# A change to a kernel

A Trainium2 kernel in raw Bass. Each change is traced through the code before it is run; then its result is given, and at the end why.

## The inputs

From the reference program:

~~~python
kernel_name = 'mk_flamingo_gated_d2_seqx_r8_b63ef2'
~~~

The reference program's inputs, by name, type and shape:

~~~text
x: float32 [8, 256, 256]
ctx_2048: float32 [8, 64, 256]
g_xattn: float32 [2]
g_ffn: float32 [2]
L0_xattn_Wq: float32 [256, 256]
L0_xattn_Wg: float32 [256, 256]
L0_xattn_bg: float32 [256]
L0_xattn_Wkv: float32 [512, 256]
L0_xattn_Wo: float32 [256, 256]
L0_ffn_router_w: float32 [8, 256]
L0_ffn_w_gate: float32 [8, 256, 176]
L0_ffn_w_up: float32 [8, 256, 176]
L0_ffn_w_down: float32 [8, 176, 256]
L0_ffn_sw_gate: float32 [256, 704]
L0_ffn_sw_up: float32 [256, 704]
L0_ffn_sw_down: float32 [704, 256]
L0_ffn_shared_gate_w: float32 [256]
L1_xattn_Wq: float32 [256, 256]
L1_xattn_bq: float32 [256]
L1_xattn_Wkv: float32 [256, 512]
L1_xattn_bkv: float32 [512]
L1_xattn_Wp: float32 [256, 256]
L1_xattn_bp: float32 [256]
L1_ffn_router_w: float32 [16, 256]
L1_ffn_gate_w: float32 [16, 176, 256]
L1_ffn_up_w: float32 [16, 176, 256]
L1_ffn_down_w: float32 [16, 256, 176]
L1_ffn_shared_gate_w: float32 [704, 256]
L1_ffn_shared_up_w: float32 [704, 256]
L1_ffn_shared_down_w: float32 [256, 704]
L1_ffn_se_gate_w: float32 [1, 256]
~~~

## The kernel

This version passes the check below. Parts that the changes do not touch are left out, as marked.

~~~python
from contextlib import ExitStack
import concourse.bass as bass
from concourse import mybir
F32 = mybir.dt.float32
F16 = mybir.dt.float16
I32 = mybir.dt.int32
U32 = mybir.dt.uint32
ACT = mybir.ActivationFunctionType
ALU = mybir.AluOpType
AX = mybir.AxisListType.X
P = 128
D = 256
# ... lines 13 to 23 left out
def gated_flamingo(nc, a, out):
    T = a["x"].shape[0]
    NT = T // P
# ... lines 27 to 40 left out
    TOPK = (2, 4)
    NG = tuple(((T * TOPK[l] + E[l] * (P - 1)) // P + 1) // 2 for l in range(2))
# ... lines 43 to 47 left out
    with ExitStack() as ctx:
# ... lines 49 to 121 left out
        bst2 = sb("bst2", [P, 2, 2, 16])
        tga = sb("tga", [P, 2])
        sgate = sb("sgate", [P, NT])
        best = sb("best", [P, NT, 8])
        expert_k = sb("expert_k", [P, NT, 8], U32)
        past_f = sb("past_f", [1, 2, 4])
        past_i = sb("past_i", [1, 2, 4], I32)
        past_seen = sb("past_seen", [1, 2, 4])
        texp = sb("texp", [1, max(NS)], I32)
        tile_e = sb("tile_e", [P, P], F16)
        texpf = sb("texpf", [P, max(NS)])
        phase = sem("phase")
        const_ready = sem("const_ready")
        ld_x = sem("ld_x"); ld_ctx = sem("ld_ctx"); ld_w0 = sem("ld_w0"); ld_w1 = sem("ld_w1")
        ld_small = sem("ld_small"); ld_rw = sem("ld_rw")
        hi_done = sem("hi_done"); lo_done = sem("lo_done")
        tg_ready = sem("tg_ready")
        stg_loaded = [sem(f"stg_loaded{i}") for i in range(4)]
        stg_split = [sem(f"stg_split{i}") for i in range(4)]
        shared_ready = [sem(f"shared_ready{l}") for l in range(2)]
        experts_ready = [sem(f"experts_ready{l}") for l in range(2)]
        shared_used = sem("shared_used"); experts_used = sem("experts_used")
        zeroed = [sem(f"zeroed{l}") for l in range(2)]
        stats_ready = sem("stats_ready"); rstd_ready = sem("rstd_ready")
        out_done = sem("out_done")
        block = ctx.enter_context(nc.Block())
        def steps(eng, total, unroll, lead, tail, fn):
            rounds = (total - lead - tail) // unroll
            for s in range(lead):
                fn(0, s)
            if rounds > 0:
                with eng.Fori(0, rounds) as i:
                    for s in range(unroll):
                        fn(i * unroll, lead + s)
            for s in range(lead + rounds * unroll, total):
                fn(0, s)
        def at_least(eng, s, base, n):
            if isinstance(base, int) and base + n <= 0:
                return
            assert isinstance(base, int) or n > 0, "a wait on a register's value has to be positive"
            if isinstance(s, Count):
                s, n = s.sem, n + s.start
            if isinstance(base, int):
                if base + n > 0:
                    eng.wait_ge(s, base + n)
            else:
                eng.wait_ge(s, base + n)
        def meet(eng, n):
            eng.drain().then_inc(phase, 1)
            eng.wait_ge(phase, 3 * n)
        brow32 = xnf[0:1, 0:3, :]
        w0f, w1f, ctxf = reg32[:, 0:2560], reg32[:, 2560:4608], reg32[:, 4608:5632]
        w0v = w0f.rearrange("p (c n) -> p c n", c=C)
        W0_PARTS = (slice(2 * D, 4 * D), slice(0, 2 * D), slice(4 * D, 5 * D))
        w1v = w1f.rearrange("p (c n) -> p c n", c=C)
        rwf = [reg32[:, 5632:5632 + C * 9], reg32[:, 5664:5664 + C * 17]]
        def inside(base, s, lo, hi):
            return not isinstance(base, int) or lo <= base + s < hi
        def bc(ap, n):
            return ap.unsqueeze(len(ap.shape)).broadcast_to(list(ap.shape) + [n])
        kv_ps = sem("kv_ps"); kv_parts = sem("kv_parts"); kv_k = sem("kv_k"); kv_kh = sem("kv_kh")
        kv_kl = sem("kv_kl"); sum_ps = sem("sum_ps"); sum_f = sem("sum_f"); sum_hi = sem("sum_hi")
        nm_ready = sem("nm_ready"); rows_ready = sem("rows_ready")
        a_xn = sem("a_xn"); a_xT = sem("a_xT"); a_xh = sem("a_xh"); a_xl = sem("a_xl"); a_qg = sem("a_qg")
        a_act = sem("a_act"); a_phi = sem("a_phi"); a_phih = sem("a_phih"); a_phil = sem("a_phil")
        a_nd = sem("a_nd"); a_og = sem("a_og"); a_ogT = sem("a_ogT"); a_ogh = sem("a_ogh")
        a_ogl = sem("a_ogl"); a_out = sem("a_out"); a_x = sem("a_x")
        la_e, la_r, la_phi, la_att, la_og = (low32[:, i] for i in range(5))
        la_t = (low32[:, 5], low32[:, 6])
        la_z = sm[:, 0:2, :]
        la_x = [(wkh[:, 2 * u], wkh[:, 2 * u + 1]) for u in range(2)]
        la_ph, la_pl, la_oh, la_ol = (wkh[:, 4 + i] for i in range(4))
        def stats(*tiles):
            nc.vector.drain()
            for n, t in enumerate(tiles):
                nc.vector.bn_stats(bst[:, n, :], x_sb[:, t, :])
            nc.vector.drain()
            for n, t in enumerate(tiles):
                nc.vector.bn_aggr(mv[:, t, :], bst[:, n, :])
        def stats_end(first, end):
# ... lines 202 to 208 stand in the diff
                for n, (i, j) in enumerate(HL):
                    last = nc.tensor.matmul(out_, lhs(i, c), rhs(j, c), start=(c == 0 and n == 0 and not begun),
                                            stop=(c == C - 1 and n == 2 and not more))
            return last
        def bias_row(out_, row):
            for h in range(2):
                last = nc.tensor.matmul(out_, ones_h[0:1, :], row[0:1, h, :], start=False, stop=(h == 1))
            return last
        KSH = SFULL + 1
        BLK = T // 512
        NSH = BLK * KSH
        HALF = KSH
        HR = 4
        def both(name, *first):
            s = sem(name)
            return Count(s, 0), Count(s, first[0])
        r_xn = both("r_xn", NT // 2)
        r_xT = both("r_xT", NT // 2)
        r_xh = both("r_xh", NT // 2)
        r_xl = both("r_xl", NT // 2)
        r_lg = both("r_lg", NT // 2)
        r_lgc = both("r_lgc", NT // 2)
        r_xd = both("r_xd", NT // 2)
        r_nm = both("r_nm", 1)
        r_shift = both("r_shift", 1)
        r_exp = both("r_exp", 1)
        r_sel = both("r_sel", 1)
        r_wd = both("r_wd", 1)
        r_count = both("r_count", 1)
        r_past = both("r_past", 1)
        r_texp = both("r_texp", 1)
        r_slots = both("r_slots", 1)
        r_rows = both("r_rows", TOPK[0])
        r_list = both("r_list", 1)
        r_numbers = both("r_numbers", 1)
        r_ids = both("r_ids", 1)
        r_place = both("r_place", 1)
        r_tiles = both("r_tiles", 1)
        stored = both("stored", 16 * (NT // 2))
        wstored = both("wstored", 32)
        s_gu = both("s_gu", NSH)
        s_silu = both("s_silu", NSH)
        s_h = both("s_h", NSH)
        s_hh = both("s_hh", NSH)
        s_hl = both("s_hl", NSH)
        s_d = both("s_d", NSH)
        s_accr = both("s_accr", BLK)
        e_xT = both("e_xT", NG[0])
        e_xh = both("e_xh", NG[0])
        e_xl = both("e_xl", NG[0])
        e_gu = both("e_gu", NG[0])
        e_silu = both("e_silu", NG[0])
        e_h = both("e_h", NG[0])
        e_hT = both("e_hT", NG[0])
        e_hh = both("e_hh", NG[0])
        e_hl = both("e_hl", NG[0])
        e_d = both("e_d", NG[0])
        e_y = both("e_y", NG[0])
        XR = 4
        CR = 4
        e_ld = list(zip(*(both(f"e_ld{u}", 32 * len(range(u, NG[0], XR))) for u in range(XR))))
        e_st = list(zip(*(both(f"e_st{u}", 16 * len(range(u, NG[0], 2))) for u in range(2))))
        c_ld, sum_ld = (list(w) for w in zip(*(both(f"c_ld{r}", 16 * TOPK[0] * NT // CR) for r in range(CR))))
        sum_ld += [Count(sem(f"sum_ld{r}"), 0) for r in range(CR, NT // 2)]
        high_ld = [Count(s.sem, s.start + 32 * len(range(u, NG[1], XR))) for u, s in enumerate(e_ld[1])]
        c_used = both("c_used", NT)
        xnf_flat = xnf[:, :, :].rearrange("p t d -> p (t d)")
        xg = [xnf_flat[:, 0:2 * XR * PK[l]].rearrange("p (r d) -> p r d", d=PK[l]) for l in range(2)]
        onehot_r = xnf_flat.bitcast(F16).rearrange("p (k r t) -> p k r t", k=4, t=NT)
        onehot_c = [w0_as_f32.bitcast(F16)[:, 0:TOPK[l] * NT * NS[l]].rearrange("p (k j t) -> p k j t", k=TOPK[l], t=NT)
                    for l in range(2)]
        numbers = [w.rearrange("p (r t) -> p r t", t=NT) for w in
                   (region[:, half - 5120:half - 5120 + P * NT], ctxT[:, :, :, :].rearrange("p h c n -> p (h c n)"))]
        yb = [w0_as_f32[:, 512 * u:512 * (u + 1)] for u in range(2)]
        expert_of = [w0_as_f32[:, 1024:1024 + NS[l] * E[l]].rearrange("p (j e) -> p j e", e=E[l]) for l in range(2)]
        stg_flat = stg[:, :, :].rearrange("p s n -> p (s n)")
        wqp32 = wqp[:, :, :, :].rearrange("p h c n -> p (h c n)").bitcast(F32)
        yr = [xnf_flat[:, r * 2 * D:(r + 1) * 2 * D].rearrange("p (k d) -> p k d", d=D) for r in range(CR)]
        y_sum = [w[:, n * D:(n + 1) * D] for w, tiles in ((stg_flat, 8), (wqp32, 4), (xnf_flat[:, 12 * D:16 * D], 4))
                 for n in range(tiles)]
        y_high = [reg32[:, t * D:(t + 1) * D] for t in range(NT)]
# ... lines 290 to 513 left out
                rows_dve(dve, l, s - CHOICES - 3)
            elif s == LIST_STEP[l] - 1:
                tiles_dve(dve, l)
            elif s == LIST_STEP[l]:
                list_dve(dve, l)
        def route_part_pe(pe, l, s):
            k_ = TOPK[l]
            if s == CHOICES + 1:
                counts_pe(pe, l)
            elif s == CHOICES + 3:
                tiles_pe(pe, l)
            elif CHOICES + 4 <= s < CHOICES + 4 + k_:
                list_pe(pe, l, s - CHOICES - 4)
        def table_dma(sp, l):
            for j in range(NT // 2):
                at_least(sp, r_xn[l], 0, j + 1)
                at_least(sp, r_xd[l], 0, j + 1)
                sp.dma_start(token_rows(xw[l], 2 * j, 2, slice(0, D)), xnf[:, 2 * j:2 * j + 2, :]).then_inc(stored[l].sem, 16)
            at_least(sp, r_wd[l], 0, 1)
            for i in range(2):
                t = i * NT // 2
                sp.dma_start(token_rows(xw[l], t, NT // 2, slice(D, PK[l])), ex[:, t:t + NT // 2, 0:E[l]])\
                    .then_inc(wstored[l].sem, 16)
        def zero_fill(sp, l):
            sp.dma_start(xw[l][T // 2:T // 2 + P, :], zero[:, 0:PK[l]]).then_inc(zeroed[l], 16)
        ZERO_PARTS = 16
        def zero_slots(sp, n):
            tiles = NS[1] // ZERO_PARTS
            sp.dma_start(ys[1][n * tiles * P:(n + 1) * tiles * P, :].rearrange("(n p) d -> n p d", p=P),
                         xw[1][T // 2:T // 2 + P, 0:D].unsqueeze(0).broadcast_to([tiles, P, D])).then_inc(table_zeroed, 16)
        def rows_dma(sp, l):
            for g in range(NG[l]):
                at_least(sp, e_y[l], 0, g + 1)
                sp.dma_start(ys[l][2 * g * P:(2 * g + 2) * P, :].rearrange("(n p) d -> p n d", p=P),
                             yb[g % 2].rearrange("p (n d) -> p n d", n=2)).then_inc(e_st[l][g % 2].sem, 16)
                if l == 0 and g % 3 == 1 and g // 3 < LOOP_ITEMS:
                    load_item(sp, FIRST_ITEMS + 4 + g // 3)
        def out_dma(sp):
            for t in range(NT):
                at_least(sp, c_used[1], 0, t + 1)
                at_least(sp, s_accr[1], 0, t // 4 + 1)
                sp.dma_start(out.rearrange("(t p) d -> t p d", p=P)[t], x_sb[:, t, :]).then_inc(out_done, 16)
        def ffn_pool(pl, l):
            def gather(g):
                at_least(pl, e_h[l], 0, g + 1 - XR)
                for n in range(2):
                    nc.gpsimd.indirect_dma_start(xg[l][:, 2 * (g % XR) + n, :], None, xw[l][:, :],
                                                 bass.IndirectOffsetOnAxis(ap=ids[:, 2 * g + n:2 * g + n + 1], axis=0))\
                        .then_inc(e_ld[l][g % XR].sem, 16)
            if l == 0:
                split_items(pl, 0, FIRST_ITEMS)
            at_least(pl, r_ids[l], 0, 1)
            at_least(pl, stored[l], 0, 16 * (NT // 2))
            at_least(pl, wstored[l], 0, 32)
            pl.wait_ge(zeroed[l], 16)
            for g in range(NG[l]):
                gather(g)
                n = g - 2
                if l == 0 and n >= 0 and n // 3 < LOOP_ITEMS:
                    split_part(pl, FIRST_ITEMS + n // 3, n % 3)
        def needed_rows(pl, end):
            at_least(pl, r_place[1], 0, 1)
            pl.wait_ge(past_ready, 1)
            past = [nc.gpsimd.value_load(past_i[0:1, u, end:end + 1], min_val=0, max_val=8 * NG[1] - 16) for u in range(2)]
            for u in range(2):
                at_least(pl, e_st[1][u], past[u], 16)
                nc.gpsimd.tensor_tensor(past_seen[:, u, end:end + 1], mhalf[0:1, 0:1], mhalf[0:1, 0:1], ALU.add)
        def stored_rows(pl, l):
            at_least(pl, r_place[l], 0, 1)
            for u in range(2):
                at_least(pl, e_st[l][u], 0, 16 * len(range(u, NG[l], 2)))
        def gather_rows(pl, t):
            r = t % CR
            at_least(pl, c_used[0], 0, t + 1 - CR)
            for k in range(TOPK[0]):
                nc.gpsimd.indirect_dma_start(yr[r][:, k, :], None, ys[0][:, :],
                                             bass.IndirectOffsetOnAxis(ap=place[:, k, t:t + 1], axis=0))\
                    .then_inc(c_ld[r].sem, 16)
        def gather_tile(pl, place_, k, t, done, add=False):
            nc.gpsimd.indirect_dma_start(place_[t], None, ys[1][:, :],
# ... lines 594 to 600 stand in the diff
            if t % 2 == 0:
                at_least(pl, sum_ld[t // 2], 0, 32)
# ... lines 603 to 612 stand in the diff
            needed_rows(pl, 0)
            for t in range(ROWS_AHEAD):
                write_low(pl, t)
            needed_rows(pl, 1)
            for t in range(ROWS_AHEAD, NT):
                add_low(pl, t - ROWS_AHEAD)
                write_low(pl, t)
            needed_rows(pl, 2)
# ... lines 621 to 630 stand in the diff
            return 6 if l == 1 and s // KSH % 2 else 4
        def sums_ahead(l):
            return 2 if l == 1 else 1
        LOW_AT = P // 2
        DOWN_PARTS = ((P, 0, 0, 0), (P, 0, 0, 1), (P, 1, 0, 0), (LOW_AT + EREM, 0, 1, 0), (LOW_AT + EREM, 0, 1, 1))
        def ffn_pe(pe, l):
            def shared_gate_up(s):
                u, k, b = s % 2, s % KSH, s // KSH
                at_least(pe, s_h[l], 0, s - 1)
                for h in range(2 if k < SFULL else 1):
                    last = mm3(PS[:, 2 * u + h, :], lambda i, c: sgu[:, i, c, (2 * k + h) * P:(2 * k + h + 1) * P],
                               lambda j, c: xnT[:, j, c, b * 512:(b + 1) * 512])
                last.then_inc(s_gu[l].sem, 1)
            def shared_down(s):
                k, v = s % KSH, s % HR
                at_least(pe, s_hl[l], 0, s + 1)
                if k == 0:
                    at_least(pe, s_accr[l], 0, s // KSH + 1 - sums_ahead(l))
                first = shared_sums(l, s)
                for i in range(4):
                    for n, (h, j) in enumerate(HL if k < SFULL else HL[:2]):
                        last = nc.tensor.matmul(PS[:, first + i // 2, i % 2 * D:(i % 2 + 1) * D],
                                                wkh[:, HR * h + v, i * P:(i + 1) * P],
                                                sdn[:, j, k, :], start=(k == 0 and n == 0 and i % 2 == 0),
                                                stop=(k == KSH - 1 and n == 1), skip_group_check=True)
                last.then_inc(s_d[l].sem, 1)
            at_least(pe, r_lgc[l], 0, NT // 2)
            pe.wait_ge(shared_ready[l], 1)
            for s in range(FIRST_STEPS[l]):
                route_part_pe(pe, l, s)
                if s < HALF:
                    shared_gate_up(s)
                if 2 <= s < HALF + 2:
                    shared_down(s - 2)
            pe.wait_ge(experts_ready[l], 1)
            at_least(pe, r_tiles[l], 0, 1)
            at_least(pe, s_h[l], 0, HALF)
            at_least(pe, s_accr[l], 0, HALF // KSH)
            at_least(pe, r_ids[l], 0, 1)
            def transposes(base, s):
                at_least(pe, e_ld[l][s % XR], base * 8, 32 * (s // XR + 1))
                for n in range(2):
                    for c in range(C):
                        last = nc.tensor.transpose(PS[:, 4 + s % 2, (2 * n + c) * P:(2 * n + c + 1) * P],
                                                   xg[l][:, 2 * (s % XR) + n, c * P:(c + 1) * P], idf[:, :])
                last.then_inc(e_xT[l].sem, 1)
            def experts(base, s):
                j = slice(2 * (base + s), 2 * (base + s) + 2) if isinstance(base, int) else bass.ds(base * 2 + 2 * s, 2)
                return nc.values_load_multi_w_load_instructions(
                    texp[0:1, j], [mybir.EngineType.PE], min_val=0, max_val=E[l] - 1,
                    skip_runtime_bounds_check_because="the table's entries are clamped to E - 1 where it is written")[1]
            def group(base, s):
                u = s % 2
                if inside(base, s, 0, NG[l] - 1):
                    transposes(base, s + 1)
                if inside(base, s, 0, NG[l]):
                    e = experts(base, s)
                    at_least(pe, e_xl[l], base, s + 1)
                    for n in range(2):
                        last = mm3(PS[:, 2 * u + n, 0:EG], lambda i, c: wkh[:, 2 * u + i, (2 * n + c) * P:(2 * n + c + 1) * P],
                                   lambda h, c: GU[l][:, bass.ds(e[n], 1), h, c, :].rearrange("p o n -> p (o n)"))
                    last.then_inc(e_gu[l].sem, 1)
                at_least(pe, e_hl[l], base, s - 1)
                if inside(base, s, 1, NG[l] + 1):
                    at_least(pe, e_h[l], base, s)
                    for n in range(2):
                        for c in range(C):
                            last = nc.tensor.transpose(PS[:, 6, (2 * c + n) * P:(2 * c + n + 1) * P],
                                                       wk1[:, 3 - u, n * EI + c * P:n * EI + (c + 1) * P], idf[:, :])
                    last.then_inc(e_hT[l].sem, 1)
                if inside(base, s, 2, NG[l] + 2):
                    e = experts(base, s - 2)
                    at_least(pe, e_y[l], base, s - 2)
                    for n in range(2):
                        for p, (r, i, c, h) in enumerate(DOWN_PARTS):
                            last = nc.tensor.matmul(PS[:, 7, n * D:(n + 1) * D],
                                                    wkh[0:r, 4 + 2 * u + i, (2 * c + n) * P:(2 * c + n + 1) * P],
                                                    DN[l][0:r, bass.ds(e[n], 1), h, c, :].rearrange("p o n -> p (o n)"),
                                                    start=(p == 0), stop=(p == len(DOWN_PARTS) - 1))
                    last.then_inc(e_d[l].sem, 1)
# ... lines 711 to 770 left out
        def ffn_dve(dve, l):
# ... lines 772 to 791 left out
            def combine_low(*tiles):
                dve.drain()
                for t in tiles:
                    at_least(dve, sum_ld[t // 2], 0, 64)
                    add_rows(t, y_sum)
            def combine_high(*tiles):
                dve.drain()
                for t in tiles:
                    of_four = range(t // 4 * 4, t // 4 * 4 + 4)
                    at_least(dve, high_ld[t // 4], 0, 16 * (4 + sum(1 for i in of_four if i not in OWN_LAST)))
                    last = add_rows(t, y_high)
                    if t not in OWN_LAST:
                        last.then_inc(c_used[1].sem, 1)
            def combine_last(*tiles):
                dve.drain()
                for t in tiles:
                    at_least(dve, sum_ld[t // 2], 0, 96)
# ... lines 809 to 868 left out
            for s in range(HALF, NSH + 3):
# ... lines 870 to 880 left out
                if l == 1 and 0 <= i - LOW_STEP < NT // 2:
                    combine_low(2 * (i - LOW_STEP), 2 * (i - LOW_STEP) + 1)
                if l == 1 and i >= HIGH_STEP and s < NSH + 2:
                    combine_high(2 * (i - HIGH_STEP), 2 * (i - HIGH_STEP) + 1)
                if l == 1 and s == NSH + 2:
                    combine_high(*range(2 * (i - HIGH_STEP), NT))
                    combine_last(*OWN_LAST)
# ... lines 888 to 1436 left out
        def split_on_pool(pl, slot, seen, cols, hi, lo, rows=P):
# ... lines 1438 to 1980 left out
~~~

## The check

Each version is built for the chip and then run in the instruction-level simulator with its race detector on. The run must end, and the outputs must be finite and agree with the reference within bounds. A version can fail by a data race, a semaphore race, a deadlock, NaN or inf, wrong values, a read of memory that it has not written, or a refusal by the build. The simulator fills memory that was never written with NaN and refuses most reads of bytes that still belong to an earlier tile.

## Change 1, to the kernel above

~~~diff
--- before.py
+++ after.py
@@ -202,7 +202,7 @@
             nc.vector.drain()
             nc.vector.tensor_scalar(ve[:, first:end], mv[:, first:end, 1], LN_EPS, None, ALU.add).then_inc(stats_ready, 1)
         EARLY = LATE = 4
-        LOW_STEP, HIGH_STEP = 8, 16
+        LOW_STEP, HIGH_STEP = 6, 14
         STATS_STEPS = (4, 8, 14)
         def mm3(out_, lhs, rhs, more=False, begun=False):
             for c in range(C):
@@ -594,7 +594,7 @@
                                          bass.IndirectOffsetOnAxis(ap=place[:, k, t:t + 1], axis=0),
                                          compute_op=ALU.add if add else ALU.bypass).then_inc(done.sem, 16)
         ROWS_AHEAD = 6
-        OWN_LAST = range(NT - ROWS_AHEAD, NT)
+        OWN_LAST = range(0, NT)
         def write_low(pl, t):
             gather_tile(pl, y_sum, 3, t, sum_ld[t // 2])
         def add_low(pl, t):
@@ -603,10 +603,6 @@
             gather_tile(pl, y_sum, 2, t, sum_ld[t // 2], add=True)
         def write_high(pl, t):
             gather_tile(pl, y_high, 1, t, high_ld[t // 4])
-        def add_high(pl, t):
-            if t % 4 == 0:
-                at_least(pl, high_ld[t // 4], 0, 64)
-            gather_tile(pl, y_high, 0, t, high_ld[t // 4], add=True)
         def write_last(pl, t):
             gather_tile(pl, y_last, 0, t, sum_ld[t // 2])
         def combine_rows(pl):
@@ -621,10 +617,9 @@
             for t in range(ROWS_AHEAD):
                 add_low(pl, NT - ROWS_AHEAD + t)
                 write_high(pl, t)
+            for t in range(ROWS_AHEAD, NT):
+                write_high(pl, t)
             needed_rows(pl, 3)
-            for t in range(ROWS_AHEAD, NT):
-                add_high(pl, t - ROWS_AHEAD)
-                write_high(pl, t)
             for t in OWN_LAST:
                 write_last(pl, t)
         def shared_sums(l, s):
~~~

### Trace

1. Hunks in order.
   - Hunk 1: `LOW_STEP, HIGH_STEP` go from 8, 16 to 6, 14. This sets where DVE calls `combine_low` and `combine_high`.
   - Hunk 2: `OWN_LAST` goes from tiles 10..15 to 0..15. It touches `y_last`, `sum_ld`, `high_ld` and `c_used[1]`.
   - Hunk 3: `add_high` is deleted, with its wait `at_least(pl, high_ld[t // 4], 0, 64)`.
   - Hunk 4: `write_high` for tiles 6..15 moves ahead of `needed_rows(pl, 3)`, and `write_last` now runs for all tiles.

2. Tile count. `y_sum` has 8 + 4 + 4 = 16 tiles, which fits NT = 16. With `BLK = T // 512` that gives BLK = 4.

3. Low step on DVE. `if l == 1 and 0 <= i - LOW_STEP < NT // 2` gives i = 6..13: i=6 combines tiles 0,1; i=9 combines 6,7; i=13 combines 14,15. All eight pairs are still covered.

4. High step. i=14 takes tiles 0,1, and each later step takes two more while `s < NSH + 2`. The final call takes `range(2 * (i - HIGH_STEP), NT)`. Does the index run past 15? The definition of i (870 to 880) and SFULL are left out. If i counts from HALF and KSH were 6, the last i would be 20. Steps 14..19 would then take tiles 0..11 and the tail 12..15, which fits. A larger KSH would overrun, but the printed lines do not show one.

5. `high_ld` counts. Before, groups 0 and 1 waited for 16*(4+4)=128 and group 2 for 96. Now no tile is outside `OWN_LAST`, so each group waits for 64. Pool issues four `write_high` per group, 16 each: tiles 0..3 give 64, 8..11 give 64, 12..15 give 64. Every increment is needed for the wait, so no partial set meets it. The removed 64 wait protected only the accumulating DMA, which is removed with it.

6. `sum_ld` counts. Pair 0 gets 32 from `write_low`, 32 from `add_low` and 32 from `write_last`, 96 in all. Pairs 3 and 7 get the same. `combine_last` waits for 96 and now visits all 16 tiles, so the total is exact.

7. Can a `write_last` increment meet `combine_low`'s wait for 64 while an `add_low` is outstanding? Pool does not wait for 64 before `write_last`, and the Trainium skill's DMA page says issue on one queue does not order completion. The same pairing existed for pairs 5..7, with `add_low` followed by `write_last` on one semaphore, and now reaches pairs 0..4. For those pairs, `add_low(0..9)` precedes `needed_rows(pl, 2)`, sixteen high gathers and `needed_rows(pl, 3)`. The distance is long, but no printed wait closes it. It remains a small possible fault.

8. Rows read early. `write_high(6..15)` reads choice 1 after `needed_rows(pl, 2)` only. Which rows does entry 2 cover? `past_i` is `[1, 2, 4]`, four ends for four choices. Choice 3 starts after end 0, choice 2 after end 1, choice 1 after end 2 and choice 0 after end 3. That reads as one end per choice over all tiles. The computation of `past_f` is left out, so a limit to the first six tiles cannot be excluded by a printed line. `write_last` reads choice 0 after end 3, as before.

9. Destinations. `write_high` writes `y_high[t]`, a separate 256-column slice of `reg32` for each t; no slot is reused and the addresses are unchanged. `write_last` writes `y_last[t]` for t = 0..9 for the first time. The definition of `y_last` is left out, so whether it has sixteen disjoint, free tiles is undecided. t up to 15 was already indexed, so a plain list would have at least sixteen entries.

10. Order of release. `combine_high` increments `c_used[1]` only for tiles not in `OWN_LAST`, so now never. `out_dma` waits for t + 1 in tile order. The increment inside `combine_last` is in left-out lines, but the old tiles 10..15 needed one there. With the tuple `*OWN_LAST` running 0..15, sixteen increments in order release all stores. x_sb then holds the low, high and last parts.

11. Deadlock? DVE waits earlier, at i=6, for gathers that need `e_st` stores. PE and DVE begin the second-half shared steps after the expert groups, and `rows_dma` waits only on `e_y`. Pool waits on nothing that DVE produces in these steps, so no cycle appears.

12. Weighing. Choices 3, 2, 1 and 0 are each added once per tile, and both load counts agree with their waits. The riskiest new access is `write_last` into `y_last[0..9]`; its data is closed for DVE by `at_least(dve, sum_ld[t // 2], 0, 96)`, while its storage rests on an unseen definition. No printed line leads to a certain failure, so a pass is forecast, with a race as the main alternative.

Verdict before the run: it passes the check (chance of passing: 64 in 100).

### Result

The version failed with a semaphore race.

~~~text
SemaphoreRace: DVE (I-7058) waits for semaphore $209 sum_ld5 >= 64, which can be met by Pool (I-2274) (incremented it to 48), Pool (I-2280) (incremented it to 64) and also by Pool (I-2400) (incremented it to 80), Pool (I-2403) (incremented it to 96): on hardware the wait may pass after either.
~~~

## Trying a fix

Step 7 found this. On sum_ld5, add_low(10) and add_low(11) give 48 and 64, write_last(10) and write_last(11) give 80 and 96. Deleting add_high's wait removed their ordering. Pool must wait for 64 before each pair's write_last; write_last covers pairs 5, 6 and 7 at once.

~~~diff
--- before.py
+++ after.py
@@ -605,4 +605,6 @@
             gather_tile(pl, y_high, 1, t, high_ld[t // 4])
         def write_last(pl, t):
+            if t % 2 == 0:
+                at_least(pl, sum_ld[t // 2], 0, 64)
             gather_tile(pl, y_last, 0, t, sum_ld[t // 2])
         def combine_rows(pl):
~~~

Before each even tile's write_last, its pair has exactly four increments issued, so 64 is reachable and means both write_low and both add_low gathers have landed. The increments to 80 and 96 then follow those that DVE counts. The wait depends only on gathers already issued, so it adds no cycle. What remains is the unseen storage of y_last[0..9] and the meaning of end 2 for write_high(6..15); either could hide a data race, though a pass is likelier. Chance of passing: 73 in 100.

The patched version passed the check.

The pass confirms that the wait for 64 closes the semaphore race, and that no further fault showed behind it in the simulator; the patched version was not run on a chip. The patch cures the fault and keeps every hunk of the change. Pool now holds `write_last` of pairs 5 to 7 until their adds land. For pairs 0 to 4 the wait is redundant, so waiting only for pairs 5 to 7 should do.

## Why change 1 failed

In the kernel before the change, the waits of `add_high` gave the proof, and the one for t = 4 already sufficed for all adds. `high_ld[1]` at 64 needs `write_high(4)` to `write_high(7)`, of which the last three are issued after `add_low(15)`. The Trainium skill's DMA page says that each engine's increment lands only after that engine's earlier writes, so the full 64 proved the adds done. A chip could let DVE read a `y_sum` whose accumulate is unfinished (not run).

The trace in hindsight. Step 7 asked the right question but dismissed it as "a small possible fault". It said of pairs 5..7 that "The same pairing existed", without asking what protected them. Step 5 said that the removed wait "protected only the accumulating DMA". Listing what `high_ld[1]` at 64 proves would have shown that the wait also covered `add_low(10)` to `add_low(15)`.

Step 7 also put the new exposure on the wrong pairs. Before `add_low(14)`, `add_low` makes Pool wait `at_least(pl, sum_ld[t // 2], 0, 32)`. That needs `write_low(15)`, which is issued after `add_low(9)`, so adds 0..9 are proven done. With the `add_high` wait gone, nothing comparable followed adds 10..15, and the checker names `sum_ld5`, the first unprotected pair.

Step 6's total of 96 is right, but a total says nothing about the intermediate 64. Step 12 put the main risk in `y_last[0..9]`, where the patched version showed no fault, although step 7 had already found the open threshold.

To carry over. When a wait on one DMA semaphore is removed, list every earlier DMA on the same queue that its full count proved complete. Then check each intermediate threshold on a shared semaphore against increments issued later.
